# Rework of the closing steps of the attention phase: last head normalisation moved between engines, and waits of the final transpose and projection chunks relaxed

A Trainium2 kernel in raw Bass, reviewed for correctness before it was run.

## The reference

~~~python
import numpy as np
import jax
import jax.numpy as jnp
def _softmax(x, axis=-1):
    return jax.nn.softmax(x, axis=axis)
def _gelu(x):
    return jax.nn.gelu(x, approximate=True)
def _silu(x):
    return jax.nn.silu(x)
def _sigmoid(x):
    return jax.nn.sigmoid(x)
def _layernorm(x, axis=-1, eps=1e-05):
    m = jnp.mean(x, axis=axis, keepdims=True)
    v = jnp.var(x, axis=axis, keepdims=True)
    return (x - m) / jnp.sqrt(v + eps)
def _scatter_add(tgt, idx, src, axis=0):
    return tgt.at[idx].add(src)
def _segment_sum(src, seg, n):
    return jax.ops.segment_sum(src, seg, n)
kernel_name = 'mk_prb_d1_jaxref_r8_f0496d'
def setup_inputs(seed: int=0):
    np.random.seed(seed)
    _w = jnp.asarray
    def _L0_attn_setup():
        import jax, jax.numpy as jnp
        import numpy as np
        import math
        NUM_HEADS = 16
        def get_slopes(n):
            def pow2(n):
                start = 2 ** (-2 ** (-(math.log2(n) - 3)))
                return [start * start ** i for i in range(n)]
            if math.log2(n).is_integer():
                return pow2(n)
            c = 2 ** math.floor(math.log2(n))
            return pow2(c) + get_slopes(2 * c)[0::2][:n - c]
        key = jax.random.key(seed)
        ks = jax.random.split(key, 5)
        B, T, C = (2, 256, 128)
        return {'x': jax.random.normal(ks[0], (B, T, C), dtype=jnp.float32), 'W_qkv': jax.random.normal(ks[1], (C, 3 * C), dtype=jnp.float32) * 0.02, 'b_qkv': jax.random.normal(ks[2], (3 * C,), dtype=jnp.float32) * 0.02, 'W_proj': jax.random.normal(ks[3], (C, C), dtype=jnp.float32) * 0.02, 'b_proj': jax.random.normal(ks[4], (C,), dtype=jnp.float32) * 0.02}
    _L0_attn_in = _L0_attn_setup()
    def _L0_ffn_setup():
        import jax, jax.numpy as jnp
        import numpy as np
        B, S, D_MODEL, D_FF, E, R, TOP_K = (4, 256, 128, 512, 8, 16, 2)
        key = jax.random.key(seed)
        ks = jax.random.split(key, 9)
        sd = 1.0 / np.sqrt(D_MODEL)
        return {'hidden_states': jax.random.normal(ks[0], (B, S, D_MODEL), jnp.float32), 'wi': jax.random.normal(ks[1], (D_FF, D_MODEL), jnp.float32) * sd, 'bi': jax.random.normal(ks[2], (D_FF,), jnp.float32) * 0.01, 'wo': jax.random.normal(ks[3], (D_MODEL, D_FF), jnp.float32) * (1.0 / np.sqrt(D_FF)), 'bo': jax.random.normal(ks[4], (D_MODEL,), jnp.float32) * 0.01, 'lora_A': jax.random.normal(ks[5], (E, R, D_MODEL), jnp.float32) * sd, 'lora_B': jax.random.normal(ks[6], (E, D_FF, R), jnp.float32) * 0.02, 'gate_w': jax.random.normal(ks[7], (E, D_MODEL), jnp.float32) * sd, 'gate_b': jax.random.normal(ks[8], (E,), jnp.float32) * 0.01}
    _L0_ffn_in = _L0_ffn_setup()
    _d = {'L0_attn_x': _L0_attn_in['x'], 'L0_attn_W_qkv': _L0_attn_in['W_qkv'], 'L0_attn_b_qkv': _L0_attn_in['b_qkv'], 'L0_attn_W_proj': _L0_attn_in['W_proj'], 'L0_attn_b_proj': _L0_attn_in['b_proj'], 'L0_ffn_wi': _L0_ffn_in['wi'], 'L0_ffn_bi': _L0_ffn_in['bi'], 'L0_ffn_wo': _L0_ffn_in['wo'], 'L0_ffn_bo': _L0_ffn_in['bo'], 'L0_ffn_lora_A': _L0_ffn_in['lora_A'], 'L0_ffn_lora_B': _L0_ffn_in['lora_B'], 'L0_ffn_gate_w': _L0_ffn_in['gate_w'], 'L0_ffn_gate_b': _L0_ffn_in['gate_b']}
    _x0 = _d['L0_attn_x']
    _d['L0_attn_x'] = jax.random.normal(jax.random.fold_in(jax.random.key(seed), 1), (4, 1024, 128), dtype=_x0.dtype)
    del _x0
    return _d
def reference(L0_attn_x, L0_attn_W_qkv, L0_attn_b_qkv, L0_attn_W_proj, L0_attn_b_proj, L0_ffn_wi, L0_ffn_bi, L0_ffn_wo, L0_ffn_bo, L0_ffn_lora_A, L0_ffn_lora_B, L0_ffn_gate_w, L0_ffn_gate_b):
    def _L0_attn_ref(x, W_qkv, b_qkv, W_proj, b_proj):
        import jax, jax.numpy as jnp
        import numpy as np
        import math
        NUM_HEADS = 16
        def get_slopes(n):
            def pow2(n):
                start = 2 ** (-2 ** (-(math.log2(n) - 3)))
                return [start * start ** i for i in range(n)]
            if math.log2(n).is_integer():
                return pow2(n)
            c = 2 ** math.floor(math.log2(n))
            return pow2(c) + get_slopes(2 * c)[0::2][:n - c]
        B, T, C = x.shape
        H = NUM_HEADS
        D = C // H
        qkv = x @ W_qkv + b_qkv
        q, k, v = jnp.split(qkv, 3, axis=-1)
        q = q.reshape(B, T, H, D).transpose(0, 2, 1, 3)
        k = k.reshape(B, T, H, D).transpose(0, 2, 1, 3)
        v = v.reshape(B, T, H, D).transpose(0, 2, 1, 3)
        slopes = jnp.asarray(get_slopes(H), dtype=jnp.float32)
        idx = jnp.arange(T)
        alibi = jnp.minimum(idx[None, :] - idx[:, None], 0).astype(jnp.float32)
        bias = slopes[:, None, None] * alibi
        scale = 1.0 / math.sqrt(D)
        scores = jnp.einsum('bhtd,bhsd->bhts', q, k) * scale + bias[None]
        w = jax.nn.softmax(scores, axis=-1)
        y = jnp.einsum('bhts,bhsd->bhtd', w, v)
        y = y.transpose(0, 2, 1, 3).reshape(B, T, C)
        return y @ W_proj + b_proj
    def _L0_ffn_ref(hidden_states, wi, bi, wo, bo, lora_A, lora_B, gate_w, gate_b):
        import jax, jax.numpy as jnp
        import numpy as np
        B, S, D_MODEL, D_FF, E, R, TOP_K = (4, 256, 128, 512, 8, 16, 2)
        logits = jnp.einsum('bsd,ed->bse', hidden_states, gate_w) + gate_b
        scores = jax.nn.softmax(logits, axis=-1)
        top_v, top_i = jax.lax.top_k(scores, TOP_K)
        val_sum = top_v.sum(axis=-1)
        out = jnp.zeros_like(hidden_states)
        for e in range(E):
            count = (top_i == e).sum(axis=-1).astype(hidden_states.dtype)
            gate = count * val_sum
            inter = jnp.einsum('bsd,fd->bsf', hidden_states, wi) + bi + jnp.einsum('bsr,fr->bsf', jnp.einsum('bsd,rd->bsr', hidden_states, lora_A[e]), lora_B[e])
            h = jax.nn.relu(inter)
            expert_out = jnp.einsum('bsf,df->bsd', h, wo) + bo
            out = out + gate[..., None] * expert_out
        return out
    x = L0_attn_x
    xn = _layernorm(x, axis=-1)
    x = x + _L0_attn_ref(xn, L0_attn_W_qkv, L0_attn_b_qkv, L0_attn_W_proj, L0_attn_b_proj) + _L0_ffn_ref(xn, L0_ffn_wi, L0_ffn_bi, L0_ffn_wo, L0_ffn_bo, L0_ffn_lora_A, L0_ffn_lora_B, L0_ffn_gate_w, L0_ffn_gate_b)
    return x
_drawn_inputs = setup_inputs
def setup_inputs(seed=0):
    import zlib
    import numpy as np
    out = dict(_drawn_inputs(seed))
    spreads = {}
    factors = {'L0_attn_W_qkv': 8.0,
     'L0_attn_b_qkv': 8.0,
     'L0_attn_W_proj': 8.0,
     'L0_attn_b_proj': 3.608,
     'L0_ffn_bi': 8.0,
     'L0_ffn_bo': 6.361,
     'L0_ffn_gate_b': 26.795}
    for name, (base, spread) in spreads.items():
        noise = np.random.default_rng([zlib.crc32(name.encode()), seed]).standard_normal(out[name].shape)
        drawn = base * np.exp(spread * noise) if base else spread * noise
        out[name] = jnp.asarray(drawn.astype(out[name].dtype))
    for name, factor in factors.items():
        out[name] = (out[name] * factor).astype(out[name].dtype)
    return out
~~~

## The kernel before

This version passed the check below.

Parts that the change does not touch are left out, as marked.

~~~python
from contextlib import ExitStack
import numpy as np
import concourse.bass as bass
from concourse import mybir
F32 = mybir.dt.float32
BF16 = mybir.dt.bfloat16
ALU = mybir.AluOpType
ACT = mybir.ActivationFunctionType
AX_X = mybir.AxisListType.X
P = 128
B, T, C, H, D = 4, 1024, 128, 16, 8
E, R, F = 8, 16, 512
NT = T // P
TILES = B * NT
CT = 4
CHUNK = CT * P
CHUNKS = TILES // CT
PAIRS = H // 2
UNITS = B * PAIRS
COMBOS_Q = (0, 0, 1, 1, 0, 2)
COMBOS_K = (0, 1, 0, 1, 2, 0)
NC = len(COMBOS_Q)
QK = NC * D
MX = 3
BR = 12
MAIN = 2 * (QK + MX)
ALL = MAIN + 2 * BR
STEP = 32
RING = 3
PROBS = 8
LAG = 2
VP = 32
M_STEPS = 5
LOADS = 7
HALVES = 2 * NT * 2
EPS = 1e-5
SCALE = 1.0 / float(np.sqrt(D))
BV, BP, BO, GB = 0, C, 2 * C, 3 * C
BQ, BK, BI = 0, 1, 2
XV, XA, XG = 0, C, 2 * C
XW = 2 * C + E
FIRST_HALVES = [(v, a, j, h) for v, a in ((0, 0), (0, 1), (1, 0)) for j in range(NT) for h in range(2)]
FFN_STEPS = 3 * (F // P)
EARLY_HALVES = {CHUNKS - 2: [0] * 6 + [1] * (FFN_STEPS - 6) + [4] + [1] * CT,
                CHUNKS - 1: [0] * 2 + [2] * (FFN_STEPS - 2) + [4] + [2] * CT}
EARLY_SUM = sum(sum(v) for v in EARLY_HALVES.values())
def wait(eng, sem, value):
    if isinstance(value, int) and value <= 0:
        return
    eng.wait_ge(sem, value)
def chunks(body, eng, ends=1):
    for c in range(ends):
        body(c, c % 2)
# ... lines 54 to 58 left out
def build(nc, x, w_q, w_k, w_x, w_i, w_b, w_o, w_p, bias_rows, bias_cols, ident_in, iota_in,
          q_rows, k_rows, const_rows, factors, out):
    with ExitStack() as ctx:
        def sb(name, shape, dt=F32):
            return ctx.enter_context(nc.sbuf_tensor(name, shape, dt))
        def sem(name):
            return ctx.enter_context(nc.semaphore(name))
        q_parts = nc.dram_tensor("q_parts", (UNITS, 2, NC, D, T), BF16, kind="Internal").ap()
        k_parts = nc.dram_tensor("k_parts", (UNITS, 2, NC, D, T), BF16, kind="Internal").ap()
# ... lines 68 to 83 left out
        psum = ctx.enter_context(nc.psum_tensor("psum", [P, 8, 512], F32))
# ... lines 85 to 89 left out
        with ExitStack() as ph:
            def tmp(name, shape, dt=F32):
                return ph.enter_context(nc.sbuf_tensor(name, shape, dt))
# ... lines 93 to 121 left out
            W_LOADS = 11
            LN_STEPS = 6
            GROUPS = (slice(0, NT), slice(NT, TILES))
            def centre(dve, b):
# ... lines 126 to 128 left out
                dve.wait_ge(s_sum, b + 1)
                nc.vector.tensor_scalar(mean[:, g], sums[:, g], 1.0 / C, None, ALU.mult).then_inc(s_mean, 1)
                dve.wait_ge(s_mean, b + 1)
                nc.vector.tensor_tensor(
# ... lines 133 to 139 left out
            def variance(dve, k):
                g = GROUPS[k]
                dve.wait_ge(s_ssq, g.stop)
                nc.vector.tensor_scalar(var[:, g], ssq[:, g], 1.0 / C, EPS, ALU.mult, ALU.add).then_inc(s_chain, 1)
            def root_of(act, k):
                act.wait_ge(s_chain, LN_STEPS * k + 1)
                nc.scalar.activation(root[:, GROUPS[k]], var[:, GROUPS[k]], ACT.Sqrt).then_inc(s_root, 1)
            def refine(dve, k):
# ... lines 148 to 150 left out
                dve.wait_ge(s_chain, done + 1)
                nc.vector.tensor_tensor(quo[:, g], var[:, g], rinv[:, g], ALU.mult).then_inc(s_chain, 1)
                dve.wait_ge(s_chain, done + 2)
                nc.vector.tensor_tensor(total[:, g], quo[:, g], root[:, g], ALU.add).then_inc(s_chain, 1)
                dve.wait_ge(s_chain, done + 3)
                nc.vector.tensor_scalar(root2[:, g], total[:, g], 0.5, None, ALU.mult).then_inc(s_chain, 1)
                dve.wait_ge(s_chain, done + 4)
                nc.vector.reciprocal(rstd[:, g], root2[:, g]).then_inc(s_chain, 1)
            def wait_norms(eng):
                eng.wait_ge(s_xc, B)
                eng.wait_ge(s_chain, LN_STEPS * len(GROUPS))
            def make_constants(dve):
                dve.wait_ge(s_w, 16 * W_LOADS)
                nc.vector.tensor_scalar(bqs[:, :], bcol[:, BQ:BQ + 1], SCALE, None, ALU.mult).then_inc(s_const, 1)
                nc.vector.tensor_copy(ident_b[:, :], ident[:, :]).then_inc(s_const, 1)
                nc.vector.tensor_scalar(bo2[:, :], brow[:, BO:BO + C], 2.0, None, ALU.mult).then_inc(s_const, 1)
            def wait_weights(eng):
                eng.wait_ge(s_w, 16 * W_LOADS)
            def wait_constants(eng):
                eng.wait_ge(s_const, 4)
            def blank_values(pool):
                nc.gpsimd.memset(v_stage[:, :, :, :, :], 0.0).then_inc(v_zero, 1)
                pool.wait_ge(v_zero, 1)
                nc.gpsimd.memset(v_stage[:, :, :, :, D:D + 1], 1.0).then_inc(v_zero, 1)
                nc.gpsimd.memset(m_pad[:, :], 0.0).then_inc(v_zero, 1)
                nc.gpsimd.memset(nought[:, :, :], 0.0).then_inc(v_zero, 1)
                pool.wait_ge(v_zero, 4)
            norms = Steps()
            norms.blank_values = blank_values
# ... lines 180 to 182 left out
            with nc.Block() as block:
# ... lines 184 to 193 left out
                @block.gpsimd
                def _(pool):
                    nc.gpsimd.memset(k_stage[:, :, :, :, :], 0.0).then_inc(k_blank, 1)
                @block.vector
                def _(dve):
# ... lines 199 to 212 left out
class Steps:
    pass
def number(t, v):
    return t * RING + v
def slot_of(v):
# ... lines 218 to 220 left out
def unit_steps(nc, sem, sb, psum, k_stage, q_stage, v_stage, factor, negmax, m_min, m_pad, nought, values, ident_b,
# ... lines 222 to 252 left out
    def stage(sp, t, v):
        u, slot = number(t, v), slot_of(v)
        wait(sp, pv_done, (u - RING + 1) * NT)
        sp.dma_start(factor[:, slot],
                     factors[bass.ds(u % PAIRS, 1)].rearrange("o p a t -> (o p) a t")).then_inc(staged[slot], 16)
        sp.dma_start(q_stage[0:2 * QK, slot],
                     q_parts[bass.ds(u, 1)].rearrange("o a c d t -> (o a c d) t")).then_inc(staged[slot], 16)
        sp.dma_start(q_stage[2 * QK:MAIN, slot], bits[1]).then_inc(staged[slot], 16)
        for a in range(2):
# ... lines 262 to 265 left out
            sp.dma_start(
                k_stage[bias(a), slot, a],
                k_bias[bass.ds(u % PAIRS, 1), a].rearrange("o r f t -> (o r) f t")).then_inc(staged[slot], 16)
    def max_half(pe, t, v, a, j, h, bank):
        u, slot = number(t, v), slot_of(v)
        if j == 0 and a == 0 and h == 0:
            pe.wait_ge(staged[slot], fill(t, v) * (LOADS * 16))
# ... lines 273 to 283 left out
    def reduce_half(dve, t, v, a, j, h, bank):
        u, slot = number(t, v), slot_of(v)
        dve.wait_ge(half_ready, u * HALVES + (a * NT + j) * 2 + h + 1)
        nc.vector.tensor_reduce(negmax[:, slot, a, j, h:h + 1], psum[:, bank, :], AX_X, ALU.max,
                                negate=True).then_inc(half_used, 1)
        if a == 1 and j == NT - 1 and h == 1:
            dve.wait_ge(half_used, (u + 1) * HALVES)
            wait(dve, m_chain, u * M_STEPS)
            nc.vector.tensor_tensor(m_min[:, :, :], negmax[:, slot, :, :, 0], negmax[:, slot, :, :, 1],
                                    ALU.min).then_inc(m_ready, 1)
    def stage_maxima(sp, t, v):
        u, slot = number(t, v), slot_of(v)
        wait(sp, mt_copied, u + 1)
        sp.dma_start(q_stage[2 * QK:MAIN, slot, :], m_rows[:, :]).then_inc(m_staged[slot], 16)
    def stage_values(pool, t, v):
        u, slot = number(t, v), slot_of(v)
        wait(pool, pv_done, (u - RING + 1) * NT)
        nc.gpsimd.tensor_copy(
            v_stage[:, slot, :, :, 0:D].rearrange("p n a d -> p (n a) d"),
            values[:, bass.ds(u, 1)].rearrange("p o n a d -> p (o n a) d")).then_inc(v_staged, 1)
    def part_maxima(pool, t, v):
        u, slot = number(t, v), slot_of(v)
        k = [0]
        def link(ins):
            ins.then_inc(m_chain, 1)
            k[0] += 1
            wait(pool, m_chain, u * M_STEPS + k[0])
        wait(pool, m_ready, u + 1)
        wait(pool, mt_ready, u)
        link(nc.gpsimd.tensor_tensor(m_parts[:, :, 0], m_min[:, :, :], nought[:, :, :], ALU.add))
        link(nc.gpsimd.tensor_tensor(m_rest[:, 0], m_min[:, :, :], m_parts[:, :, 0], ALU.subtract))
        link(nc.gpsimd.tensor_tensor(m_parts[:, :, 1], m_rest[:, 0], nought[:, :, :], ALU.add))
        link(nc.gpsimd.tensor_tensor(m_rest[:, 1], m_rest[:, 0], m_parts[:, :, 1], ALU.subtract))
        link(nc.gpsimd.tensor_tensor(m_parts[:, :, 2], m_rest[:, 1], nought[:, :, :], ALU.add))
    def turn_maxima(pe, t, v, bank):
        u = number(t, v)
        pe.wait_ge(m_chain, (u + 1) * M_STEPS)
        nc.tensor.transpose(psum[:, bank].bitcast(BF16)[:, 0:P], m_pad[:, :],
                            ident_b[:, :]).then_inc(mt_ready, 1)
    def copy_maxima(act, t, v, bank):
        u = number(t, v)
        act.wait_ge(mt_ready, u + 1)
        if not (isinstance(t, int) and v == 0):
# ... lines 327 to 336 left out
def phase1(nc, ph, sem, psum, acc, values, brow, bcol, ident, xc, wq, wk, wx, wi, wb, wo, iota,
           bqs, bo2, rstd, norms, q_parts, k_parts, steps):
    def tmp(name, shape, dt=F32):
        return ph.enter_context(nc.sbuf_tensor(name, shape, dt))
# ... lines 341 to 388 left out
    NF = F // P
    VX_BANKS = (3, 4, 0, 3)
    SWAPPED, SHIFTED = 12, 14
    PICK = 18
# ... lines 393 to 396 left out
    with nc.Block() as block:
        @block.gpsimd
        def _(pool):
            def norm(c, par):
                wait(pool, xt_ready, c - 1)
                if isinstance(c, int) and c == NT // CT:
                    norms.wait(pool)
                nc.gpsimd.tensor_tensor(
                    xn[:, par], xc[:, bass.ds(c * CT, CT), :],
                    rstd[:, bass.ds(c * CT, CT)].unsqueeze(2).to_broadcast([P, CT, C]), ALU.mult).then_inc(xn_ready, 1)
            def residual(c):
                nc.gpsimd.tensor_tensor(
                    acc[:, bass.ds(c * CT, CT), :], acc[:, bass.ds(c * CT, CT), :],
                    brow[:, BP:BP + C].unsqueeze(1).to_broadcast([P, CT, C]), ALU.add).then_inc(res_ready, 1)
            def mask(c, par):
                wait(pool, vx_copied, (c + 1) * CT)
                wait(pool, pick, c * PICK + SWAPPED)
                wait(pool, mt_ready, 2 * c)
                for j, sel in enumerate((hot[:, 0], swap[:, :])):
                    nc.gpsimd.tensor_tensor(
                        masked[:, j].rearrange("p n (e r) -> p (n e) r", r=R),
                        xa[:, par].rearrange("p n (e r) -> p (n e) r", r=R),
                        sel.rearrange("p n e -> p (n e)").unsqueeze(2).to_broadcast([P, CT * E, R]),
                        ALU.mult).then_inc(mask_ready, 1)
            def hidden(c, fs):
                for f in fs:
                    wait(pool, in2_used, c * NF + f + 1)
                    if f == 0:
                        wait(pool, y_ready, c)
                    nc.gpsimd.tensor_tensor(hid[:, f], relu[:, f % 2, 0], relu[:, f % 2, 1],
                                            ALU.add).then_inc(hid_ready, 1)
            norms.wait_weights(pool)
            norm(0, 0)
            norm(1, 1)
            norms.blank_values(pool)
            mask(0, 0)
            def body(c, par):
# ... lines 434 to 439 left out
                residual(c)
            chunks(body, pool, 2)
            steps.stage_values(pool, 0, 0)
            steps.stage_values(pool, 0, 1)
            steps.part_maxima(pool, 0, 0)
        @block.tensor
        def _(pe):
# ... lines 447 to 584 left out
        def _(dve):
            def copy_products(c, par):
                for n in range(CT):
                    dve.wait_ge(vx_ready, c * CT + n + 1)
                    bank = psum[:, VX_BANKS[n]]
                    nc.vector.tensor_tensor(
                        values[:, bass.ds((c // 2) * PAIRS, PAIRS), bass.ds((c % 2) * CT + n, 1)].rearrange(
                            "p u o a d -> p (u o) (a d)"),
                        bank[:, XV:XV + C].rearrange("p (u w) -> p u w", u=PAIRS),
# ... lines 594 to 612 left out
            def wide(a):
                return a.unsqueeze(2).to_broadcast([P, CT, E])
            def linker(c, step):
                def link(ins):
# ... lines 617 to 620 left out
            def choose(c, par):
# ... lines 622 to 627 left out
                for j in range(2):
                    link(nc.vector.tensor_tensor(below[:, :, :], source, wide(top[:, j]), ALU.is_lt))
                    link(nc.vector.scalar_tensor_tensor(
                        cand[:, :, :].rearrange("p n e -> p (n e)"), below[:, :, :].rearrange("p n e -> p (n e)"),
                        float(E), iota[:, :, :].rearrange("p n e -> p (n e)"), ALU.mult, ALU.add))
                    link(nc.vector.tensor_reduce(first[:, j], cand[:, :, :], AX_X, ALU.min))
                    link(nc.vector.tensor_tensor(hot[:, j], iota[:, :, :], wide(first[:, j]), ALU.is_equal))
                    if j == 0:
                        link(nc.vector.scalar_tensor_tensor(
                            rest[:, :, :].rearrange("p n e -> p (n e)"), hot[:, 0].rearrange("p n e -> p (n e)"),
                            -3e38, logit[:, par].rearrange("p n e -> p (n e)"), ALU.mult, ALU.add))
                        link(nc.vector.tensor_reduce(top[:, 1], rest[:, :, :], AX_X, ALU.max))
                        source = rest[:, :, :]
# ... lines 641 to 645 left out
            def gate_sum(c, par):
# ... lines 647 to 652 left out
                link(nc.vector.tensor_scalar(etop[:, :], egap[:, :], 1.0, None, ALU.add))
                link(nc.vector.tensor_tensor(vsum[:, par], etop[:, :], einv[:, :], ALU.mult))
                assert step[0] == PICK
            def add_output(c, par):
                wait(dve, y_chain, 2 * c)
                dve.wait_ge(y_ready, c + 1)
                nc.vector.tensor_tensor(outb[:, :, :], psum[:, 5, :].rearrange("p (n d) -> p n d", n=CT),
                                        bo2[:, :].unsqueeze(1).to_broadcast([P, CT, C]), ALU.add).then_inc(y_chain, 1)
                dve.wait_ge(y_chain, 2 * c + 1)
                dve.wait_ge(res_ready, c + 1)
                for n in range(CT):
                    tile = acc[:, bass.ds(c * CT + n, 1), :].rearrange("p o d -> p (o d)")
                    last = nc.vector.scalar_tensor_tensor(tile, outb[:, n], vsum[:, par, n:n + 1], tile,
                                                          ALU.mult, ALU.add)
                last.then_inc(y_chain, 1)
            norms.centre(dve, 1)
# ... lines 669 to 697 left out
        def _(sp):
            def store(c):
                for j, (dst, combos) in enumerate(((q_parts, COMBOS_Q), (k_parts, COMBOS_K))):
                    view = dst.rearrange("(b u) a c d t -> b c (u a) d t", b=B)
                    sp.wait_ge(split, 10 * c + 5 * j + 5)
                    for m, part in enumerate(combos):
                        sp.dma_start(
                            view[bass.ds(c // 2, 1), m, :, :, bass.ds((c % 2) * CHUNK, CHUNK)].rearrange(
                                "o g d t -> (o g) d t"),
                            parts[:, j, part]).then_inc(parts_out[j], 16)
# ... lines 708 to 720 left out
def phase2(nc, sem, psum, values, heads_out, ident, ident_b, k_stage, q_stage, v_stage, factor,
           acc, wp, out, steps):
    with ExitStack() as ph:
        def tmp(name, shape, dt=F32):
            return ph.enter_context(nc.sbuf_tensor(name, shape, dt))
        probs = tmp("probs", [P, PROBS, 2, CHUNK])
        y_cols = tmp("y_cols", [P, CHUNK])
        y_turned = tmp("y_turned", [P, CT, 4, D + 1])
        y_inv = tmp("y_inv", [P, CT, 4])
        turned = tmp("turned", [P, 2, CHUNK])
        s_ready = sem("scores_in_psum")
# ... lines 732 to 734 left out
        pv_done, yt_copied = steps.pv_done, steps.yt_copied
        y_done = sem("y_normalised")
        y_copied = sem("y_copied")
        yt_ready = sem("y_t_in_psum")
        y_inverse = sem("y_inverse")
        turn_ready = sem("heads_t_in_psum")
        turn_copied = sem("heads_t_copied")
        out_ready = sem("projection_in_psum")
        out_added = sem("projection_added")
        stored = sem("output_stored")
        EARLY = CHUNKS - NT // CT
        TURN_BANK = [4] * (EARLY + 1) + [0]
        OUT_BANK = [5] * (EARLY + 1) + [1]
        TILE_STEPS = 2 * NT
        y_ps = psum[:, 6]
        IN_TURN = (7, 4, 5)
        TURNS = HALVES + 2
        Y_STEP, M_STEP = 4, 6
        Y_TURN, M_TURN = 4 * (Y_STEP + 1), 4 * (M_STEP + 1) + 1
        LAST_TURN = (UNITS - 1 + Y_TURN) % len(IN_TURN)
        def bank_of(v, turn):
            return IN_TURN[(v + turn) % len(IN_TURN)]
        def half_turn(i, k):
            n = 4 * i + k
            return n + (n >= Y_TURN) + (n + 1 >= M_TURN)
        def half_of(t, v, i, k):
            j, h = 2 * (i % CT) + k // 2, k % 2
            if i < CT:
                return None if beyond(t, v + 1) else (t, v + 1, 1, j, h)
            return None if beyond(t, v + 2) else (t, v + 2, 0, j, h)
        def beyond(t, v):
            return isinstance(t, int) and v >= UNITS
        def final(t, v):
            return isinstance(t, int) and v == UNITS - 1
        def units(body, eng):
            body(0, 0)
            body(0, 1)
            with eng.Fori(0, (UNITS - 5) // RING) as t:
                for v in range(2, RING + 2):
                    body(t, v)
            for v in range(UNITS - 3, UNITS):
                body(0, v)
        with nc.Block() as block:
            @block.sync
            def _(sp):
                def body(t, v):
                    if not beyond(t, v + 2):
                        steps.stage(sp, t, v + 2)
                    if not beyond(t, v + 1):
                        steps.stage_maxima(sp, t, v + 1)
                units(body, sp)
                for c in range(CHUNKS):
                    sp.wait_ge(out_added, c + 1)
                    sp.dma_start(out.rearrange("b (n p) d -> p (b n) d", p=P)[:, c * CT:(c + 1) * CT, :],
                                 acc[:, c * CT:(c + 1) * CT, :]).then_inc(stored, 16)
                sp.wait_ge(stored, 16 * CHUNKS)
            @block.gpsimd
            def _(pool):
                def norm_y(t, v):
                    u = number(t, v)
                    pool.wait_ge(y_inverse, u + 1)
                    for a in range(2):
                        nc.gpsimd.tensor_tensor(
                            heads_out[:, :, bass.ds(u * 2 * D + a * D, D)].rearrange("p (c q) d -> p c q d", c=2),
                            y_turned[:, :, 2 * a:2 * a + 2, 0:D].rearrange("p q c d -> p c q d"),
                            y_inv[:, :, 2 * a:2 * a + 2].rearrange("p q c -> p c q").unsqueeze(3).to_broadcast(
                                [P, 2, CT, D]), ALU.mult).then_inc(y_done, 1)
                def body(t, v):
                    u, slot = number(t, v), slot_of(v)
                    for i in range(NT):
                        c = i // CT
                        wait(pool, e_ready, u * TILE_STEPS + 2 * i + c + 1)
                        tile = probs[:, (2 * i + c) % PROBS, :, (i % CT) * P:(i % CT + 1) * P]
                        nc.gpsimd.tensor_tensor(
                            tile, tile,
                            factor[:, slot],
                            ALU.mult).then_inc(d_ready, 1)
                        if i == 1 and not beyond(t, v + 2):
                            steps.stage_values(pool, t, v + 2)
                        if i == NT // 2 and not beyond(t, v + 1):
                            steps.part_maxima(pool, t, v + 1)
                        if i == 5 and not (isinstance(t, int) and v == 0):
                            norm_y(t, v - 1)
                units(body, pool)
                norm_y(0, UNITS - 1)
            @block.tensor
            def _(pe):
                def scores(t, v, i, c, a):
                    u, slot = number(t, v), slot_of(v)
                    n = 2 * i + c
                    if n == 0 and a == 0:
                        pe.wait_ge(m_staged[slot], fill(t, v) * 16)
                    if a == 0:
                        wait(pe, e_ready, u * TILE_STEPS + n - 1)
                    for t0, t1, form, rows in regions_by_queries(i, c):
                        ins = nc.tensor.matmul(
                            psum[:, 2 * c + a, t0 - c * 512:t1 - c * 512],
                            k_stage[0:rows, slot, a, form, i * P:(i + 1) * P],
                            q_stage[0:rows, slot, t0:t1], start=True, stop=True)
                    if a == 1:
                        ins.then_inc(s_ready, 1)
                def weigh(t, v, i):
                    u, slot = number(t, v), slot_of(v)
                    if i == 0:
                        pe.wait_ge(v_staged, u + 1)
                        wait(pe, y_copied, u)
                    pe.wait_ge(e_ready, u * TILE_STEPS + 2 * i + 2)
                    pe.wait_ge(d_ready, u * NT + i + 1)
                    for a in range(2):
                        for c in range(2):
                            g = 32 * (2 * a + c)
                            ins = nc.tensor.matmul(y_ps[g:g + VP, :], v_stage[:, slot, i, a, :],
                                                   probs[:, (2 * i + c) % PROBS, a, :],
                                                   start=(i == 0), stop=(i == NT - 1))
                    ins.then_inc(pv_done, 1)
                def wait_turn(t, v, turn):
                    u = number(t, v)
                    halves = turn - (turn > Y_TURN) - (turn > M_TURN)
                    prev, pu = turn - len(IN_TURN), u
                    if prev < 0:
                        prev, pu = prev + TURNS, u - 1
                    last = isinstance(u, int) and pu * TURNS + prev >= (UNITS - 2) * TURNS + half_turn(CT, 0)
                    if isinstance(u, int) and (last or pu < 0 or (pu == 0 and prev == Y_TURN)):
                        wait(pe, steps.half_used, min(UNITS * HALVES, HALVES * (u + 1) + 16 + max(halves - 2, 0)))
                        wait(pe, yt_copied, u if turn > Y_TURN else u - 1)
                        wait(pe, mt_copied, min(UNITS, u + 2 if turn > M_TURN else u + 1))
                    elif prev == Y_TURN:
                        wait(pe, yt_copied, pu)
                    elif prev == M_TURN:
                        wait(pe, mt_copied, pu + 2)
                    else:
                        n = prev - (prev > Y_TURN) - (prev > M_TURN)
                        wait(pe, steps.half_used, HALVES * (pu + 1) + 16 + n + 1)
                def turn_y(t, v, bank):
                    u = number(t, v)
                    pe.wait_ge(y_copied, u + 1)
                    for q in range(CT):
                        ins = nc.tensor.transpose(psum[:, bank, q * P:(q + 1) * P], y_cols[:, q * P:(q + 1) * P], ident[:, :])
                    ins.then_inc(yt_ready, 1)
                def turn_heads(c):
                    batch = c * CT // NT
                    pe.wait_ge(y_done, 2 * PAIRS * (batch + 1))
                    wait(pe, turn_copied, c)
                    if c == 0:
                        pe.wait_ge(steps.half_used, UNITS * HALVES)
                        pe.wait_ge(mt_copied, UNITS)
                        pe.wait_ge(yt_copied, UNITS - 2)
                    for n in range(CT):
                        ins = nc.tensor.transpose(psum[:, TURN_BANK[c], n * P:(n + 1) * P],
                                                  heads_out[:, c * CT % NT + n, batch * C:(batch + 1) * C],
                                                  ident[:, :])
                    ins.then_inc(turn_ready, 1)
                def project(c):
                    pe.wait_ge(turn_copied, c + 1)
                    wait(pe, out_added, c)
                    for n in range(CT):
                        ins = nc.tensor.matmul(psum[:, OUT_BANK[c], n * P:(n + 1) * P],
                                               turned[:, c % 2, n * P:(n + 1) * P], wp[:, :], start=True, stop=True)
                    ins.then_inc(out_ready, 1)
                rest = FIRST_HALVES[EARLY_SUM:]
                for half in rest:
                    steps.first_half(pe, *half, 4)
                def body(t, v):
                    start = isinstance(t, int) and v == 0
                    for i in range(NT):
                        def max_part(k):
                            half = half_of(t, v, i, k)
                            if half is not None:
                                wait_turn(t, v, half_turn(i, k))
                                steps.max_half(pe, *half, bank_of(v, half_turn(i, k)))
                        max_part(0)
                        if i >= LAG:
                            weigh(t, v, i - LAG)
                        elif not start:
                            weigh(t, v - 1, NT + i - LAG)
                        max_part(1)
                        scores(t, v, i, 0, 0)
                        scores(t, v, i, 0, 1)
                        max_part(2)
                        scores(t, v, i, 1, 0)
                        scores(t, v, i, 1, 1)
                        max_part(3)
                        if i == Y_STEP and not start:
                            wait_turn(t, v, Y_TURN)
                            turn_y(t, v - 1, bank_of(v, Y_TURN))
                        if i == M_STEP and not beyond(t, v + 1):
                            wait_turn(t, v, M_TURN)
                            steps.turn_maxima(pe, t, v + 1, bank_of(v, M_TURN))
                        if final(t, v):
                            if 1 <= i <= EARLY:
                                project(i - 1)
                            if i < EARLY:
                                turn_heads(i)
                units(body, pe)
                for i in range(NT - LAG, NT):
                    weigh(0, UNITS - 1, i)
                pe.wait_ge(yt_copied, UNITS - 1)
                turn_y(0, UNITS - 1, IN_TURN[LAST_TURN])
                turn_heads(EARLY)
                turn_heads(EARLY + 1)
                project(EARLY)
                project(EARLY + 1)
            @block.scalar
            def _(act):
                def copy_y(t, v):
                    u = number(t, v)
                    act.wait_ge(pv_done, (u + 1) * NT)
                    wait(act, yt_ready, u)
                    nc.scalar.activation(y_cols[:, :], y_ps, ACT.Copy).then_inc(y_copied, 1)
                def copy_yt(t, v, bank):
                    u = number(t, v)
                    act.wait_ge(yt_ready, u + 1)
                    wait(act, y_done, 2 * u)
                    nc.scalar.activation(y_turned[:, :, :, :].rearrange("p q g w -> p (q g) w"),
                                         psum[:, bank].rearrange("p (g w) -> p g w", w=VP)[:, :, 0:D + 1],
                                         ACT.Copy).then_inc(yt_copied, 1)
                def body(t, v):
                    u = number(t, v)
                    for i in range(NT):
                        for c in range(2):
# ... lines 955 to 962 left out
                            copy_yt(t, v - 1, bank_of(v, Y_TURN))
                        if i == M_STEP and not beyond(t, v + 1):
                            steps.copy_maxima(act, t, v + 1, bank_of(v, M_TURN))
                units(body, act)
                copy_y(0, UNITS - 1)
                copy_yt(0, UNITS - 1, IN_TURN[LAST_TURN])
                act.wait_ge(turn_ready, EARLY + 1)
                nc.scalar.activation(turned[:, EARLY % 2], psum[:, TURN_BANK[EARLY]], ACT.Copy).then_inc(turn_copied, 1)
            @block.vector
            def _(dve):
                def invert_sums(t, v):
                    u = number(t, v)
                    wait(dve, y_done, 2 * u)
                    dve.wait_ge(yt_copied, u + 1)
                    nc.vector.reciprocal(y_inv[:, :, :], y_turned[:, :, :, D]).then_inc(y_inverse, 1)
                def copy_turned(c):
                    dve.wait_ge(turn_ready, c + 1)
                    wait(dve, out_ready, c - 1)
                    nc.vector.tensor_copy(turned[:, c % 2], psum[:, TURN_BANK[c]]).then_inc(turn_copied, 1)
                def add_projection(c):
                    dve.wait_ge(out_ready, c + 1)
                    tiles = acc[:, c * CT:(c + 1) * CT, :].rearrange("p n d -> p (n d)")
                    nc.vector.tensor_tensor(tiles, psum[:, OUT_BANK[c]], tiles, ALU.add).then_inc(out_added, 1)
                for half in FIRST_HALVES[EARLY_SUM:]:
                    steps.reduce_half(dve, 0, *half, 4 + half[-1])
                def body(t, v):
                    for i in range(NT):
                        for k in range(4):
                            if half_of(t, v, i, k) is not None:
                                steps.reduce_half(dve, *half_of(t, v, i, k), bank_of(v, half_turn(i, k)))
                        if i == 5 and not (isinstance(t, int) and v == 0):
                            invert_sums(t, v - 1)
                        if final(t, v):
                            if 1 <= i <= EARLY:
                                add_projection(i - 1)
                            if i < EARLY:
                                copy_turned(i)
                units(body, dve)
                invert_sums(0, UNITS - 1)
                copy_turned(EARLY + 1)
                add_projection(EARLY)
                add_projection(EARLY + 1)
def regions_by_keys(j, h):
    lo, hi = h * 512, h * 512 + 512
    spans = ((0, j * P, 1, ALL), (j * P, (j + 1) * P, 0, ALL), ((j + 1) * P, T, 0, MAIN))
    return [(max(lo, s0), min(hi, s1), form, rows) for s0, s1, form, rows in spans if max(lo, s0) < min(hi, s1)]
def regions_by_queries(i, c):
    lo, hi = c * 512, c * 512 + 512
    spans = ((0, i * P, 0, MAIN), (i * P, (i + 1) * P, 0, ALL), ((i + 1) * P, T, 1, ALL))
    return [(max(lo, t0), min(hi, t1), form, rows) for t0, t1, form, rows in spans if max(lo, t0) < min(hi, t1)]
def rounded(v):
    bits = np.asarray(v, np.float32).view(np.uint32)
    return ((bits + 0x7FFF + ((bits >> 16) & 1)) & 0xFFFF0000).astype(np.uint32).view(np.float32)
def constants():
    def parts3(v):
        v = np.asarray(v, np.float32)
        a = rounded(v)
        b = rounded(v - a)
        return a, b, rounded(v - a - b)
    def bits(v):
        return (rounded(v).view(np.uint32) >> 16).astype(np.uint16)
    start = 2.0 ** (-2.0 ** (-(np.log2(H) - 3)))
    slopes = np.array([start * start ** i for i in range(H)]).astype(np.float32)
    pos = np.arange(T)
    lane = pos % P
    steps = range(1, P // STEP)
    q_rows = np.zeros((BR, T), np.float32)
    for m in steps:
        q_rows[m - 1] = lane >= m * STEP
    q_rows[3:6] = 1.0
    q_rows[6:9] = lane
    q_rows[9:12] = (pos // P - NT // 2) * P
    k_rows = np.zeros((H, BR, 2, T), np.float32)
    factors = np.zeros((P, H, P), np.float32)
    s_l, t_l = np.arange(P)[:, None], np.arange(P)[None, :]
    for h in range(H):
        step = rounded(slopes[h:h + 1] * np.float32(STEP))[0]
        for m in steps:
            k_rows[h, m - 1, 0] = np.where(lane < m * STEP, -step, 0.0)
# ... lines 1042 to 1053 left out
def kernel(L0_attn_x, L0_attn_W_qkv, L0_attn_b_qkv, L0_attn_W_proj, L0_attn_b_proj, L0_ffn_wi, L0_ffn_bi,
# ... lines 1055 to 1075 left out
    for name, a in laid.items():
        a = np.ascontiguousarray(a)
        arrays[f"in_{name}"] = a
        args[name] = nc.dram_tensor(f"in_{name}", a.shape, mybir.dt.from_np(a.dtype), kind="ExternalInput").ap()
    args["out"] = nc.dram_tensor("out", (B, T, C), F32, kind="ExternalOutput").ap()
# ... lines 1081 to 1084 left out
~~~

## The change

The change shortens the serial tail after the last attention unit. The last unit's normalisation of the weighted sums runs on the vector engine, directly after the reciprocal it depends on, instead of crossing to GpSimd and back. The final two chunks of head transposes and output projections use separate PSUM banks (4 and 0, 5 and 1). Their waits are therefore capped at `EARLY`, so that the last chunk's transposes and matmuls no longer wait for the chunk before it to be evacuated.

~~~diff
--- before.py
+++ after.py
@@ -773,8 +773,17 @@
                 for v in range(2, RING + 2):
                     body(t, v)
             for v in range(UNITS - 3, UNITS):
                 body(0, v)
+        def norm_y(eng, tensor_tensor, t, v):
+            u = number(t, v)
+            eng.wait_ge(y_inverse, u + 1)
+            for a in range(2):
+                tensor_tensor(
+                    heads_out[:, :, bass.ds(u * 2 * D + a * D, D)].rearrange("p (c q) d -> p c q d", c=2),
+                    y_turned[:, :, 2 * a:2 * a + 2, 0:D].rearrange("p q c d -> p c q d"),
+                    y_inv[:, :, 2 * a:2 * a + 2].rearrange("p q c -> p c q").unsqueeze(3).to_broadcast(
+                        [P, 2, CT, D]), ALU.mult).then_inc(y_done, 1)
         with nc.Block() as block:
             @block.sync
             def _(sp):
                 def body(t, v):
@@ -789,17 +798,8 @@
                                  acc[:, c * CT:(c + 1) * CT, :]).then_inc(stored, 16)
                 sp.wait_ge(stored, 16 * CHUNKS)
             @block.gpsimd
             def _(pool):
-                def norm_y(t, v):
-                    u = number(t, v)
-                    pool.wait_ge(y_inverse, u + 1)
-                    for a in range(2):
-                        nc.gpsimd.tensor_tensor(
-                            heads_out[:, :, bass.ds(u * 2 * D + a * D, D)].rearrange("p (c q) d -> p c q d", c=2),
-                            y_turned[:, :, 2 * a:2 * a + 2, 0:D].rearrange("p q c d -> p c q d"),
-                            y_inv[:, :, 2 * a:2 * a + 2].rearrange("p q c -> p c q").unsqueeze(3).to_broadcast(
-                                [P, 2, CT, D]), ALU.mult).then_inc(y_done, 1)
                 def body(t, v):
                     u, slot = number(t, v), slot_of(v)
                     for i in range(NT):
                         c = i // CT
@@ -813,11 +813,10 @@
                             steps.stage_values(pool, t, v + 2)
                         if i == NT // 2 and not beyond(t, v + 1):
                             steps.part_maxima(pool, t, v + 1)
                         if i == 5 and not (isinstance(t, int) and v == 0):
-                            norm_y(t, v - 1)
+                            norm_y(pool, nc.gpsimd.tensor_tensor, t, v - 1)
                 units(body, pool)
-                norm_y(0, UNITS - 1)
             @block.tensor
             def _(pe):
                 def scores(t, v, i, c, a):
                     u, slot = number(t, v), slot_of(v)
@@ -873,9 +872,9 @@
                     ins.then_inc(yt_ready, 1)
                 def turn_heads(c):
                     batch = c * CT // NT
                     pe.wait_ge(y_done, 2 * PAIRS * (batch + 1))
-                    wait(pe, turn_copied, c)
+                    wait(pe, turn_copied, min(c, EARLY))
                     if c == 0:
                         pe.wait_ge(steps.half_used, UNITS * HALVES)
                         pe.wait_ge(mt_copied, UNITS)
                         pe.wait_ge(yt_copied, UNITS - 2)
@@ -885,9 +884,9 @@
                                                   ident[:, :])
                     ins.then_inc(turn_ready, 1)
                 def project(c):
                     pe.wait_ge(turn_copied, c + 1)
-                    wait(pe, out_added, c)
+                    wait(pe, out_added, min(c, EARLY))
                     for n in range(CT):
                         ins = nc.tensor.matmul(psum[:, OUT_BANK[c], n * P:(n + 1) * P],
                                                turned[:, c % 2, n * P:(n + 1) * P], wp[:, :], start=True, stop=True)
                     ins.then_inc(out_ready, 1)
@@ -998,8 +997,9 @@
                             if i < EARLY:
                                 copy_turned(i)
                 units(body, dve)
                 invert_sums(0, UNITS - 1)
+                norm_y(dve, nc.vector.tensor_tensor, 0, UNITS - 1)
                 copy_turned(EARLY + 1)
                 add_projection(EARLY)
                 add_projection(EARLY + 1)
 def regions_by_keys(j, h):
~~~

## The check

The check is the build for the chip, then a run in the instruction-level simulator with its race detector on. The run must end, and the outputs must be finite and agree with the reference within bounds. The ways it can end:

A. it passes
B. a data race: two accesses to the same memory (SBUF, PSUM or DRAM) that nothing orders, a PSUM bank conflict among them
C. a semaphore race: a wait that different increments can meet, or an increment or clear that is not ordered with a wait and can change what the wait sees
D. deadlock or hang: instructions wait on each other for ever, whether the build finds the cycle, the simulator stops, or the run times out
E. NaN or inf turns up in an output or on the way
F. wrong values: finite, but they differ from the reference by more than the check allows
G. a read of memory that was never written or still holds another tile's data, or an access out of bounds
H. the build refuses the kernel: no space, an operand or instruction that the hardware rules do not allow, or a check of the builder such as low-precision accumulation
I. the chip stops the program with an error

## The review, before the run

Numbers used: `UNITS` = 32, `CHUNKS` = 8, `EARLY` = 8 - 2 = 6. `TURN_BANK` is 4 for chunks 0 to 6 and 0 for chunk 7. `OUT_BANK` is 5 for chunks 0 to 6 and 1 for chunk 7.

**`turn_copied` (least trust).** DVE increments it for chunks 0 to 5 in the final unit's body. ACT then increments it for chunk 6, after `act.wait_ge(turn_ready, EARLY + 1)`, which is 7. DVE increments it for chunk 7 in `copy_turned(EARLY + 1)`, after `turn_ready` 8 and `out_ready` 6.

Before the change, `turn_heads(7)` waited for `turn_copied` 7. `turn_ready` 8 could not appear until ACT's copy had landed, so the order was ACT to 7, then DVE to 8.

Now `wait(pe, turn_copied, min(c, EARLY))` gives 6 for both chunks 6 and 7. PE runs `turn_heads(6)`, `turn_heads(7)`, then `project(6)`. ACT's copy into `turned[:, 0]` and DVE's copy into `turned[:, 1]` can be in flight together, each about to add one to a semaphore standing at 6.

`project(6)` waits `pe.wait_ge(turn_copied, c + 1)`, which is 7, and reads `turned[:, 0]`. Either increment satisfies that wait. If DVE's lands first, PE reads a slot ACT has not finished.

DVE's only relevant waits, `turn_ready` 8 and `out_ready` 6, both come from PE work that no longer depends on ACT's copy. ACT normally starts earlier, by four transposes, so simulated values are probably right. No line guarantees the order, however. `project(7)` waits for 8, which needs both increments, and is sound.

**`y_done`, now with two producers.** Pool supplies 62 through unit 30. `invert_sums(0, 31)` waits `y_done` 62 before DVE's `norm_y`, so DVE's two increments are ordered after Pool's. The waits for 48 and 64 are unambiguous.

**`y_inverse`, `y_inv`, `y_turned`.** DVE waits `yt_copied` 32 in `invert_sums`, then `y_inverse` 32 inside `norm_y`. The same-engine read-after-write therefore has a semaphore, and nothing rewrites either buffer afterwards.

**`heads_out`.** Unit 31 writes columns 496 to 511. Early transposes read batches 0 to 2, columns 0 to 383. Chunks 6 and 7 wait for `y_done` 64. Safe.

**Bank 0 for `turn_heads(7)`.** Its last reader is ACT's exponential. `weigh(0, 31, 7)` already made PE wait for `e_ready` 31·16 + 16 = 512, so all score reads are finished. ACT copying bank 4 at the same time touches a different bank.

**Bank 1 for `project(7)`.** The same `e_ready` wait covers it. `out_added` has DVE as its only producer, and its cap at 6 still protects bank 5 for `project(6)`. `add_projection(6)` reads bank 5 while PE writes bank 1.

**Bank 4 for `turn_heads(6)`.** It waits `turn_copied` 6, which means `copy_turned(5)` is done. The last `turn_y` uses `LAST_TURN` = (31 + 20) mod 3 = 0, which is bank 7, so there is no clash.

**`turned` reuse.** Slot 1 is protected by `out_ready` 6. Slot 0 is protected because `turn_ready` 7 follows `project(4)` in PE order.

**Deadlock.** The DVE tail is `invert_sums`, `norm_y`, `copy_turned(7)`, `add_projection(6)`, `add_projection(7)`. PE needs `y_done` 64 before the transposes and ACT's and DVE's copies before the projections. There is no cycle, and the counts end at `turn_copied` 8, `out_ready` 8 and `out_added` 8.

**Build and numerics.** The moved `tensor_tensor` keeps its operands: three free dimensions, all in SBUF from partition 0, with the same multiply. DVE can take it. No new uninitialised read appears.

The one suspicion that no line closes is the `turn_copied` 7 wait. A race detector should report it as a wait that unordered increments from ACT and DVE can meet. It could instead surface as a data race on `turned[:, 0]`.

A 0.09, B 0.10, C 0.76, D 0.01, E 0.005, F 0.01, G 0.005, H 0.015, I 0.005

Forecast: C

## The result

The version failed with a semaphore race.

~~~text
SemaphoreRace: PE (I-5142) waits for semaphore $160 heads_t_copied >= 7, which can be met by Activation (I-5784) (incremented it to 7) and also by DVE (I-6517) (incremented it to 8): on hardware the wait may pass after either.
~~~

## The repair

A later version passed the same check. Against the failing version:

~~~diff
--- before.py
+++ after.py
@@ -733,18 +733,19 @@
         d_ready = sem("diagonal_done")
         m_staged, v_staged, mt_copied = steps.m_staged, steps.v_staged, steps.mt_copied
         pv_done, yt_copied = steps.pv_done, steps.yt_copied
         y_done = sem("y_normalised")
         y_copied = sem("y_copied")
         yt_ready = sem("y_t_in_psum")
         y_inverse = sem("y_inverse")
         turn_ready = sem("heads_t_in_psum")
         turn_copied = sem("heads_t_copied")
+        last_copied = sem("last_heads_t_copied")
         out_ready = sem("projection_in_psum")
         out_added = sem("projection_added")
         stored = sem("output_stored")
         EARLY = CHUNKS - NT // CT
         TURN_BANK = [4] * (EARLY + 1) + [0]
         OUT_BANK = [5] * (EARLY + 1) + [1]
         TILE_STEPS = 2 * NT
         y_ps = psum[:, 6]
         IN_TURN = (7, 4, 5)
@@ -878,19 +879,22 @@
                         pe.wait_ge(steps.half_used, UNITS * HALVES)
                         pe.wait_ge(mt_copied, UNITS)
                         pe.wait_ge(yt_copied, UNITS - 2)
                     for n in range(CT):
                         ins = nc.tensor.transpose(psum[:, TURN_BANK[c], n * P:(n + 1) * P],
                                                   heads_out[:, c * CT % NT + n, batch * C:(batch + 1) * C],
                                                   ident[:, :])
                     ins.then_inc(turn_ready, 1)
                 def project(c):
-                    pe.wait_ge(turn_copied, c + 1)
+                    if c == CHUNKS - 1:
+                        pe.wait_ge(last_copied, 1)
+                    else:
+                        pe.wait_ge(turn_copied, c + 1)
                     wait(pe, out_added, min(c, EARLY))
                     for n in range(CT):
                         ins = nc.tensor.matmul(psum[:, OUT_BANK[c], n * P:(n + 1) * P],
                                                turned[:, c % 2, n * P:(n + 1) * P], wp[:, :], start=True, stop=True)
                     ins.then_inc(out_ready, 1)
                 rest = FIRST_HALVES[EARLY_SUM:]
                 for half in rest:
                     steps.first_half(pe, *half, 4)
                 def body(t, v):
@@ -971,19 +975,20 @@
             def _(dve):
                 def invert_sums(t, v):
                     u = number(t, v)
                     wait(dve, y_done, 2 * u)
                     dve.wait_ge(yt_copied, u + 1)
                     nc.vector.reciprocal(y_inv[:, :, :], y_turned[:, :, :, D]).then_inc(y_inverse, 1)
                 def copy_turned(c):
                     dve.wait_ge(turn_ready, c + 1)
                     wait(dve, out_ready, c - 1)
-                    nc.vector.tensor_copy(turned[:, c % 2], psum[:, TURN_BANK[c]]).then_inc(turn_copied, 1)
+                    nc.vector.tensor_copy(turned[:, c % 2], psum[:, TURN_BANK[c]]).then_inc(
+                        last_copied if c == CHUNKS - 1 else turn_copied, 1)
                 def add_projection(c):
                     dve.wait_ge(out_ready, c + 1)
                     tiles = acc[:, c * CT:(c + 1) * CT, :].rearrange("p n d -> p (n d)")
                     nc.vector.tensor_tensor(tiles, psum[:, OUT_BANK[c]], tiles, ALU.add).then_inc(out_added, 1)
                 for half in FIRST_HALVES[EARLY_SUM:]:
                     steps.reduce_half(dve, 0, *half, 4 + half[-1])
                 def body(t, v):
                     for i in range(NT):
                         for k in range(4):
~~~

## Which parts matter

Each of these was run through the same check:

- only the part of the repair at lines 742 to 742 (from `out_ready = sem("projection_in_psum")`) of the failing version: failed with a semaphore race, as before
- the repair without its part at lines 887 to 887 (from `pe.wait_ge(turn_copied, c + 1)`) of the failing version: deadlocked ("DeadlockException: Deadlock detected! / simulate(): machine quiescent with 6 timeline(s) still parked — deadlock: /   core 0 I-2583: parked on SemWait { wait: SyncWait { sync_type: semaphore, id: 163, ant_name: Some("projection_added"), wait_mode: sem_ge_imm, wait_value: Some(8), wait_reg: None }, receive_overhead_ns: 0 }")
- the repair without its part at lines 980 to 980 (from `nc.vector.tensor_copy(turned[:, c % 2], psum[:, TURN_BANK[c]]).then_in`) of the failing version: failed with a semaphore race, as before

## Why

The failing wait is the first line of `project(6)`, `pe.wait_ge(turn_copied, c + 1)`, which asks for 7. In the failing version no other wait on `turn_copied` (`heads_t_copied`) asks for 7, because `turn_heads` is capped at 6. The line that made it ambiguous is in `turn_heads`: `wait(pe, turn_copied, min(c, EARLY))`, with `EARLY` = 6.

`turn_copied` has two producers. DVE adds one for each of chunks 0 to 5, ACT adds one for chunk 6, and DVE adds one for chunk 7 in `copy_turned(EARLY + 1)`.

Before the change, `turn_heads(7)` waited for 7, so PE could not raise `turn_ready` to 8 until ACT's copy had counted. DVE's last copy needs `turn_ready` 8, so its increment always followed ACT's.

With the cap, `turn_heads(7)` waits only for 6. PE raises `turn_ready` to 7 and then to 8 with nothing from ACT in between. ACT starts on 7 and DVE starts on 8. DVE's other wait, `out_ready` 6, was met by `project(5)`. Both copies may then be in flight with the semaphore at 6.

Whichever finishes first makes it 7 and lets `project(6)` read `turned[:, 0]`, which only ACT writes for that chunk. In the simulated run ACT made it 7 and DVE made it 8. The detector objects that nothing fixes this order, which is what the message says.

The repair gives DVE's last increment its own semaphore. `copy_turned` now raises `last_copied` when `c == CHUNKS - 1`, and `project(7)` waits for `last_copied` 1. `turn_copied` then ends at 7: DVE's six increments, then ACT's. ACT's is ordered after the six because `turn_ready` 7 follows `turn_heads(6)`, which waits for 6. Each wait now has one possible meaning, so this is a cure and not a silenced check. The overlap the cap was meant to gain is kept.

The runs of parts agree:
- Declaring `last_copied` alone leaves both increments on `turn_copied`, and the race stays.
- Leaving out the change in `copy_turned` also keeps DVE's increment on `turn_copied`, and the race stays. By the code `project(7)` would also wait for an increment that never comes, but the run reported the race.
- Leaving out the change in `project` deadlocks. In code order, SP's store loop comes first, then `project(EARLY + 1)` at the end of PE's stream, then `add_projection(EARLY + 1)` at the end of DVE's. PE waits for `turn_copied` 8, which now stops at 7. DVE waits for `out_ready` 8 from that projection. SP waits for `out_added` 8 from DVE. That last is the printed wait on `projection_added`, since only SP's store of chunk 7 asks for 8.

The move of `norm_y` to DVE and the cap `min(c, EARLY)` on `out_added` stand unchanged in the passing version. They have nothing to do with the fault. `out_added` has DVE as its only producer.

Putting back `wait(pe, turn_copied, c)` in `turn_heads` while keeping the rest should also remove the race, at the price of the overlap; not run. The evidence does not show whether DVE's copy ever finishes before ACT's, because the check stopped at the ordering.

## On a chip

It could do harm. If DVE's copy completed first, PE could project chunk 6 from `turned[:, 0]` while it still held some of chunk 4's data, giving wrong output with no error; this rests on the code and on the Trainium skill's "Trainium Architecture — The Big Picture", by which engines run in parallel and meet only through semaphores. ACT starts four transposes earlier, so the bad order may be rare; no chip run is shown.

## The review in hindsight

The forecast was right, and the review named the same wait, value and pair of engines as the tool. The deciding step was to list the producers of `turn_copied` and ask what had ordered them before: "the order was ACT to 7, then DVE to 8".

It then followed the new cap, which gives 6 for both chunks 6 and 7, and checked that DVE's remaining waits, `turn_ready` 8 and `out_ready` 6, no longer depend on ACT's copy.

It did not let probable timing close the question. It noted that ACT normally starts first and still required a line that guarantees it. It applied the same test to `y_done`, to which the change gave a second producer, and found the order there in `invert_sums`. It also cleared the `out_added` cap, which the repair kept. No real flaw shows.

## What to carry to other kernels

When a wait is relaxed, look beyond the buffer it protects: it may also have fixed the order in which two engines increment a shared semaphore. For every semaphore with more than one producer, list the increments and find the line that orders each one against the waits between them. If two increments can be in flight together and a wait needs one of them in particular, give one of the two its own semaphore. Move the increment and its wait together and recount the other waits on the old semaphore, since moving only the increment deadlocked here.
